# A change to a kernel

A Trainium2 kernel in raw Bass. Each change is traced through the code before it is run; then its result is given, and at the end why.

## The inputs

From the reference program:

~~~python
kernel_name = 'mk_macaron_d1_jaxref_r8_9a9d88'
~~~

The reference program's inputs, by name, type and shape:

~~~text
L0_attn_X: float32 [16, 256, 256]
L0_attn_Wq: float32 [256, 512]
L0_attn_Wk: float32 [256, 256]
L0_attn_Wv: float32 [256, 256]
L0_attn_Wo: float32 [512, 256]
L0_ffn_w_norm: float32 [256]
L0_ffn_w_router: float32 [256, 32]
L0_ffn_w_gate: float32 [32, 256, 176]
L0_ffn_w_up: float32 [32, 256, 176]
L0_ffn_w_down: float32 [32, 176, 256]
L0_ffn_sw_gate: float32 [256, 704]
L0_ffn_sw_up: float32 [256, 704]
L0_ffn_sw_down: float32 [704, 256]
L0_ffn_w_shared_gate: float32 [256, 1]
~~~

## The kernel

This version passes the check below. Parts that the changes do not touch are left out, as marked.

~~~python
from contextlib import ExitStack
import numpy as np
import concourse.bass as bass
from concourse import mybir
P = 128
F32 = mybir.dt.float32
F32R = mybir.dt.float32r
BF16 = mybir.dt.bfloat16
I32 = mybir.dt.int32
U32 = mybir.dt.uint32
ALU = mybir.AluOpType
ACT = mybir.ActivationFunctionType
AX = mybir.AxisListType
SEQS, SEQ, C = 16, 256, 256
T = SEQS * SEQ
KC = C // P
HEADS, KV_HEADS, HD = 16, 8, 32
REP = HEADS // KV_HEADS
E, TOPK, FE = 32, 4, 176
FS = 704
CAP = 128
LN_EPS, RMS_EPS = 1e-5, 1e-6
BLK = 512
NB = T // BLK
TJ = BLK // P
MT = 6
LAST = FS - 5 * P
GU = 2 * MT - 1
RW = E + 2
PAD = P
# ... lines 31 to 37 left out
HELD_X = 4
ZW = C + E
TILES = T // P
# ... lines 41 to 43 left out
class Stage:
    def __init__(self, signals):
        self.signals = signals
# ... lines 47 to 53 left out
def split_matmul(nc, out, w_hi, w_lo, x_hi, x_lo, first, last):
    nc.tensor.matmul(out, w_hi, x_hi, start=first, stop=False)
    nc.tensor.matmul(out, w_lo, x_hi, start=False, stop=False)
    return nc.tensor.matmul(out, w_hi, x_lo, start=False, stop=last)
class SharedWeights:
    def __init__(self, nc, m, ins, sb, sem):
        self.ins, self.m, self.nc = ins, m, nc
# ... lines 61 to 104 stand in the diff
        dve.wait_ge(self.down_hi_made, 1)
        for hi, lo, raw in self.down_splits:
            dve.tensor_tensor(lo, raw, hi.bitcast(F32), ALU.subtract).then_inc(self.lo_made, 1)
        dve.tensor_copy(self.m.down_lo[LAST:P, MT - 1, :], self.m.zeros[LAST:P, 0:C]).then_inc(self.lo_made, 1)
class AttentionWeights:
    def __init__(self, nc, m, ins, sb, sem):
        self.ins, self.m = ins, m
# ... lines 112 to 114 left out
        self.loaded = sem("attention_loaded")
        self.hi_made = sem("attention_hi_made")
        self.splits = []
    def list_splits(self):
        m = self.m
        for k in range(KC):
            for group in range(2):
                for r in range(REP):
                    q = self.q[:, k, :].rearrange("p (g j r d) -> p g r j d", g=2, r=REP, d=HD)[:, group, r]
                    n = REP * group + r
                    hi = m.qk_hi[:, k, n, :].rearrange("p (j d) -> p j d", d=HD)
                    lo = m.qk_lo[:, k, n, :].rearrange("p (j d) -> p j d", d=HD)
# ... lines 127 to 130 left out
    def load_tables(self, sp):
# ... lines 132 to 138 left out
        for dst, src in loads:
            sp.dma_start(dst, src).then_inc(self.loaded, 16)
        self.n_loads = len(loads) + 3
    def load_projections(self, sp):
        for dst, name in ((self.q, "Wq"), (self.k, "Wk"), (self.v, "Wv")):
            sp.dma_start(dst[:], self.ins[name].rearrange("(k p) n -> p k n", p=P)).then_inc(self.loaded, 16)
    def high_part(self, act, n):
        if n == 0:
            act.wait_ge(self.loaded, 16 * self.n_loads)
        hi, lo, raw = self.splits[n]
        act.copy(hi, raw).then_inc(self.hi_made, 1)
    def low_part(self, dve, n):
        hi, lo, raw = self.splits[n]
        dve.wait_ge(self.hi_made, n + 1)
        dve.tensor_tensor(lo, raw, hi.bitcast(F32), ALU.subtract)
class Front:
    def __init__(self, nc, m, src, sb, sem):
        self.m, self.src = m, src
# ... lines 157 to 161 left out
        self.half = sb("half", [P, 2, TJ], F32)
# ... lines 163 to 175 left out
    def load(self, sp, b, q):
        sp.dma_start(self.x[:, q], self.src[bass.ds(b * BLK, BLK), :].rearrange("(j p) c -> p j c", p=P)
                     ).then_inc(self.x_loaded[q], 16)
    def step(self, dve, ins, apart=False):
# ... lines 180 to 185 left out
    def statistics(self, dve, b, q, n):
        dve.wait_ge(self.x_loaded[q], 16 * (n + 1))
        for j in range(TJ):
            ins = dve.bn_stats(self.stats[:, j, :], self.x[:, q, j, :])
        self.step(dve, ins, apart=True)
        for j in range(TJ):
            ins = dve.bn_aggr(self.moments[:, q, j, :], self.stats[:, j, :])
        self.step(dve, ins)
        var, var_in = self.moments[:, q, :, 1], self.var_in
        self.step(dve, dve.tensor_scalar(var_in[:, q, 0, :], var, LN_EPS, None, ALU.add))
        self.step(dve, dve.reciprocal(var_in[:, q, 1, :], var_in[:, q, 0, :]))
        self.step(dve, dve.tensor_tensor(var_in[:, q, 1, :], var_in[:, q, 1, :], var, ALU.mult))
        dve.tensor_scalar(var_in[:, q, 1, :], var_in[:, q, 1, :], RMS_EPS, None, ALU.add).then_inc(self.vars_ready, 1)
    def scales(self, pool, b, q):
        pool.wait_ge(self.vars_ready, b + 1)
        pool.tensor_tensor(self.rstd[:, q], self.var_in[:, q], self.m.neg_half[:], ALU.pow).then_inc(self.rstd_ready, 1)
        pool.tensor_scalar(self.back[:, q], self.moments[:, q, :, 0], -1.0, None, ALU.mult)
        pool.wait_ge(self.rstd_ready, b + 1)
        pool.tensor_tensor(self.z_scale[:, q], self.rstd[:, q, 0], self.rstd[:, q, 1], ALU.mult)
        pool.tensor_scalar(self.half[:, q], self.rstd[:, q, 0], 0.5, None, ALU.mult).then_inc(self.factors_ready, 1)
        pool.wait_ge(self.factors_ready, b + 1)
# ... lines 207 to 288 stand in the diff
        def sb(name, shape, dt, scope=ctx):
            return scope.enter_context(nc.sbuf_tensor(f"{name}_{tag}", shape, dt))
        def psum(name, shape):
            return ctx.enter_context(nc.psum_tensor(f"{name}_{tag}", shape, F32))
        signals = []
        begun = {}
        def sem(name, total=0):
            if name not in m.shared:
                m.shared[name] = (nc.alloc_semaphore(name=name), total)
                signals.append(m.shared[name][0])
                begun[signals[-1]] = 0
            else:
                begun[m.shared[name][0]] = m.shared[name][1]
            return m.shared[name][0]
        def reached(engine, signal, value):
            engine.wait_ge(signal, begun.get(signal, 0) + value)
# ... lines 305 to 309 left out
        LEAD = 18
# ... lines 311 to 319 left out
        gathered_rows = sb("rows", [P, HELD_ROWS, ZW], F32)
# ... lines 321 to 326 left out
        weights, attention_weights = None, None
        with ExitStack() as until_routed:
# ... lines 329 to 333 left out
            if attention_next:
                weights = SharedWeights(nc, m, ins, lambda name, shape, dt: sb(name, shape, dt, until_routed), sem)
# ... lines 336 to 348 left out
        base = sb("base", [P, HELD_X, TJ, C], F32)
# ... lines 350 to 369 left out
        silu = sb("silu", [P, 2, BLK], F32)
        act_gu = sb("act_gu", [P, 2, BLK], F32)
        a_hi = sb("a_hi", [P, MT, BLK], F32R)
# ... lines 373 to 380 stand in the diff
        base = [base[:, n] for n in range(HELD_X)] + [base_fourth[:]]
        back = [x[:, 0], x[:, 1], spare[:, 0], spare[:, 1]]
        zT = [psum(f"zT{k}", [P, BLK]) for k in range(KC)]
        small = psum("small", [P, BLK])
        logits = small[:, 0:TJ * RW].rearrange("p (j e) -> p j e", e=RW)
        upto = small[:, 256:256 + P]
# ... lines 387 to 417 left out
        gu_ready = sem("gu_ready", GU * NB)
        silu_ready = sem("silu_ready", MT * NB)
        prod_ready = sem("prod_ready", MT * NB)
        a_hi_ready = sem("a_hi_ready", MT * NB)
        a_lo_ready = sem("a_lo_ready", MT * NB)
# ... lines 423 to 456 left out
        def pieces_beside(e):
            first = LEAD + 2 * e + e // 2
# ... lines 459 to 479 left out
        def make_z(r, pieces=range(TJ)):
# ... lines 481 to 484 left out
            for j in pieces:
                nc.scalar.activation(z[:, q, j, :], x[:, q, j, :], ACT.Identity, bias=front.z_shift[:, q, j:j + 1],
                                     scale=front.z_scale[:, q, j:j + 1]).then_inc(z_ready, 1)
        def x_hi_parts(r):
# ... lines 489 to 491 left out
            for k in range(KC):
                reached(act, zT_ready, r * KC + k + 1)
                nc.scalar.activation(x_hi[h][:, k, :], zT[k][:], ACT.Copy, scale=m.w_norm[:, k:k + 1]).then_inc(hi_ready, 1)
        def x_lo_parts(r):
            for k in range(KC):
                reached(dve, hi_ready, r * KC + k + 1)
                dve.scalar_tensor_tensor(out=x_lo[held(r)][:, k, :], in0=zT[k][:], scalar=m.w_norm[:, k:k + 1],
                                         in1=x_hi[held(r)][:, k, :].bitcast(F32), op0=ALU.mult,
                                         op1=ALU.subtract).then_inc(lo_ready, 1)
        def input_split(pe):
            reached(pe, lo_ready, KC)
        def on_sync(sp, before, following):
# ... lines 504 to 511 left out
            def store_z(r):
                reached(sp, z_ready, TJ * (r + 1))
                sp.dma_start(block_rows(m.z_rows, r)[:, :, 0:C], z[:, r % 2]).then_inc(z_stored[r % 2], 16)
            def store_probs(r):
                reached(sp, probs_ready, r + 1)
                sp.dma_start(block_rows(m.z_rows, r)[:, :, C:ZW], probs[:, r % 2]).then_inc(probs_stored[r % 2], 16)
            def store_base(r):
                reached(sp, base_ready, TJ * (r + 1))
                sp.dma_start(block_rows(acc, r), base[held(r)]).then_inc(base_stored, 16)
            def store_out(b):
# ... lines 522 to 525 left out
                sp.dma_start(block_rows(acc, b), base[held(b)]).then_inc(out_stored[held(b)], 16)
# ... lines 527 to 544 left out
            def load_down(e):
                sp.dma_start(w_down[:, e % HELD_W, :, :], ins["w_down"][e].rearrange("(p k) n -> p k n", k=2)
                             ).then_inc(w_down_loaded[e % HELD_W], 16)
            def slot(b, f, r, s):
# ... lines 549 to 558 left out
                store_counts(r)
                if r == NB - 1:
                    load_ranks()
                if s is not None and s + 1 < NB:
# ... lines 563 to 568 stand in the diff
            if before:
                before.wait_stored(sp)
            if attention_weights:
                attention_weights.load_tables(sp)
# ... lines 573 to 579 left out
            for e in range(HELD_W):
                load_gate_up(e)
                load_down(e)
            for e in range(HELD_W, E):
# ... lines 584 to 586 left out
                load_down(e)
# ... lines 588 to 606 left out
        def on_gpsimd(pool, before, following):
            def make_base(r):
                q = r % 2
                reached(pool, front.scales_ready, r + 1)
                if MERGED <= r < NB - 1:
                    reached(pool, out_stored[held(r)], 16)
                for j in range(TJ):
                    pool.tensor_scalar(base[held(r)][:, j, :], x[:, q, j, :], front.base_scale[:, q, j:j + 1],
                                       front.base_shift[:, q, j:j + 1], ALU.mult, ALU.add).then_inc(base_ready, 1)
            def gather(e):
# ... lines 617 to 619 left out
                pool.indirect_dma_start(
                    out=gathered_rows[:, n, :], out_offset=None, in_=m.z_rows,
                    in_offset=bass.IndirectOffsetOnAxis(ap=slots[:, e:e + 1], axis=0),
                    bounds_check=last_row, oob_is_err=False).then_inc(gathered[n], 16)
            def add(e):
                at_least(pool, added, 16 * e)
                reached(pool, y_scaled, e + 1)
                pool.indirect_dma_start(
                    out=acc, out_offset=bass.IndirectOffsetOnAxis(ap=slots[:, e:e + 1], axis=0),
# ... lines 629 to 634 stand in the diff
            for r in range(1, NB - 2):
                if r > 1 or not before:
                    front.scales(pool, r, r % 2)
                make_base(r)
                if weights and r == 1:
                    weights.high_down(pool)
            for r in range(NB - 2, NB):
                front.scales(pool, r, r % 2)
            for r in range(NB - 2, NB):
                make_base(r)
            for q in range(2):
                reached(pool, z_stored[q], 16 * (NB // 2))
# ... lines 647 to 652 stand in the diff
            for e in range(E):
                add(e)
                if e + HELD_ROWS < E:
                    gather(e + HELD_ROWS)
        def on_tensor(pe, before, following):
            def turn_logits(r):
                reached(pe, lT_taken, r + 1)
                at_least(pe, counted, r)
                for j in range(TJ):
                    last = nc.tensor.transpose(logits[:, j, :], logitsT[0:RW, j * P:(j + 1) * P], m.ident[0:RW, 0:RW])
                last.then_inc(logits_ready, 1)
            def count(r):
                reached(pe, chosen_ready, r + 1)
                for j in range(TJ):
                    at = slice(j * E, (j + 1) * E)
                    for k in range(TOPK):
                        last = nc.tensor.matmul(upto[at, :], chosen[:, j * TOPK + k, :], m.upto[:], start=k == 0,
                                                stop=k == TOPK - 1)
                last.then_inc(pos_ready, 1)
            def tile_starts():
                reached(pe, counted, NB)
                reached(pe, rank_loaded, 16 * 4)
                nc.tensor.matmul(starts, m.earlier[:], rank[:, :, P - 1], start=True, stop=True).then_inc(starts_ready, 1)
            def find(r):
                reached(pe, in_tile_ready, 1)
                at_least(pe, lists_ready, r if r > 4 else r - 1)
                for n in range(4):
                    g, e = divmod(r * 4 + n, E8)
                    at = slice(g * TILES, (g + 1) * TILES)
                    last = nc.tensor.matmul(listed(r)[:, n, :], in_tile[at, e, :], rank[at, e, :], start=True, stop=True)
                last.then_inc(listed_ready, 1)
# ... lines 684 to 690 stand in the diff
                    elif (c - behind) % 2 == 0:
                        reached(pe, silu_ready, b * MT + (c - behind) // 2 + 1)
                    else:
                        reached(pe, prod_ready, b * MT + (c - behind) // 2 + 1)
                last = split_matmul(nc, gu_bank(b, c)[:], m.gu_hi[:, k, c, :], m.gu_lo[:, k, c, :],
# ... lines 696 to 698 left out
            def down_proj(b, j, mts):
                bank = down_bank(b, j)
                if mts[0] == 0:
# ... lines 702 to 707 left out
                    if weights and b == 0 and j == 0:
                        reached(pe, weights.lo_made, weights.total)
                at = slice(j * P, (j + 1) * P)
# ... lines 711 to 812 left out
            def turn_products(e):
                reached(pe, prod_done, e + 1)
                reached(pe, xT_copied, min(e + 2, E))
                for k in range(2):
                    last = nc.tensor.transpose(prodT_ps[:, k, :], prod[:, e % 2, k:FE:2], m.ident[:])
# ... lines 818 to 825 left out
                for k in range(2):
                    last = nc.tensor.matmul(y_ps, prodT[:, e % 2, k, :], w_down[:, n, k, :], start=k == 0, stop=k == 1)
                last.then_inc(y_ready, 1)
# ... lines 829 to 835 stand in the diff
                slot(b, *ROUTES[b])
            lead()
            turn_rows(0)
# ... lines 839 to 854 left out
        def on_scalar(act, before, following):
            def take_logits(r):
                reached(act, lT_ready, r + 1)
                at_least(act, logits_ready, r)
                nc.scalar.copy(logitsT[0:RW, :], zT[0][0:RW, :]).then_inc(lT_taken, 1)
            def exponentials(r):
# ... lines 861 to 865 left out
                nc.scalar.activation(warm[:], m.w_norm[:, 0:1], ACT.Silu).then_inc(warmed, 1)
            def silu_of(b, mt):
# ... lines 868 to 872 left out
                else:
                    nc.scalar.activation(silu[LAST:P, mt % 2, :], bank[0:LAST, :], ACT.Silu).then_inc(silu_ready, 1)
            def a_hi_part(b, mt):
# ... lines 876 to 878 left out
                nc.scalar.copy(a_hi[rows_, mt, :], act_gu[rows_, mt % 2, :]).then_inc(a_hi_ready, 1)
# ... lines 880 to 929 left out
            def followup(p):
                if p < LAST_PIECE:
                    b, i = piece_of(p)
                    if i < GU * HALVES and i % 4 == 1:
# ... lines 934 to 945 left out
                at_least(act, added, 16 * (e - HELD_Y + 1))
                nc.scalar.activation(y[:, e % HELD_Y, :], y_ps, ACT.Copy,
                                     scale=gathered_rows[:, e % HELD_ROWS, C + e:C + e + 1]).then_inc(y_scaled, 1)
# ... lines 949 to 958 stand in the diff
            for b in range(1, MERGED):
                slot(b, *ROUTES[b])
            for p in range(0, LEAD):
# ... lines 962 to 974 left out
        def on_vector(dve, before, following):
            def step(ins_, apart=False):
                front.step(dve, ins_, apart)
            def statistics(r):
                if r < NB:
                    front.statistics(dve, r, r % 2, r // 2)
# ... lines 981 to 1011 left out
            def take_counts(r):
                reached(dve, pos_ready, r + 1)
                at_least(dve, counts_stored[r % 2], 16 * (r // 2))
                dve.tensor_copy(counts[:, r % 2, :], upto).then_inc(counted, 1)
# ... lines 1016 to 1026 left out
            def list_tiles():
# ... lines 1028 to 1030 left out
                dve.tensor_copy(rank[:, :, P - 1], m.tile_f[:].to_broadcast([P, E8])).then_inc(in_tile_ready, 1)
            def list_experts(r):
# ... lines 1033 to 1042 left out
                dve.scalar_tensor_tensor(out=slots[:, r * 4:(r + 1) * 4], in0=token[:, s], scalar=-float(P),
                                         in1=local[:, s], op0=ALU.add, op1=ALU.add).then_inc(lists_ready, 1)
# ... lines 1045 to 1055 left out
            def a_lo_part(b, mt):
                reached(dve, a_hi_ready, b * MT + mt + 1)
                if mt < MT - 1:
                    dve.tensor_tensor(a_lo[:, mt, :], act_gu[:, mt % 2, :], a_hi[:, mt, :].bitcast(F32),
                                      ALU.subtract).then_inc(a_lo_ready, 1)
                else:
                    dve.tensor_tensor(a_hi[LAST:P, mt, :], act_gu[0:LAST, mt % 2, :], a_hi[0:LAST, mt, :].bitcast(F32),
                                      ALU.subtract).then_inc(a_lo_ready, 1)
            def outputs(b, half):
# ... lines 1065 to 1072 left out
                for j in (2 * half, 2 * half + 1):
                    if b < MERGED or b == NB - 1:
                        under = base[h] if b < MERGED else back[b - MERGED]
                        dve.scalar_tensor_tensor(out=base[h][:, j, :], in0=down_bank(b, j), scalar=half_gate[:, b, j:j + 1],
                                                 in1=under[:, j, :], op0=ALU.mult, op1=ALU.add).then_inc(out_ready, 1)
# ... lines 1078 to 1080 left out
            def combine(b):
                reached(dve, reloaded[b - MERGED], 16)
                dve.tensor_tensor(base[held(b)], base[held(b)], back[b - MERGED], ALU.add).then_inc(combined, 1)
# ... lines 1084 to 1162 left out
            def followup(p):
# ... lines 1164 to 1168 left out
                if 1 <= p <= LAST_PIECE:
# ... lines 1170 to 1177 left out
                    for half in range(2):
                        if i == ends[half]:
                            outputs(b, half)
            def copy_rows(e):
                reached(dve, xT_ready, e + 1)
                at_least(dve, gu_done, e - 1)
                for k in range(KC):
                    last = dve.tensor_scalar(xT[:, e % 2, k, :], xT_ps[:, k, :], m.w_norm_pairs[:, k:k + 1], None,
# ... lines 1186 to 1192 left out
                reached(dve, prodT_ready, e + 1)
                at_least(dve, y_ready, e - 1)
                dve.tensor_copy(prodT[:, e % 2], prodT_ps).then_inc(prodT_copied, 1)
# ... lines 1196 to 1205 stand in the diff
            lead()
            copy_rows(0)
            for e in range(E):
                if e + 1 < E:
                    copy_rows(e + 1)
                first, *middle, last_piece = pieces_beside(e)
                followup(first)
# ... lines 1213 to 1233 left out
        stage.on_sync, stage.on_gpsimd, stage.on_tensor = on_sync, on_gpsimd, on_tensor
        stage.on_scalar, stage.on_vector = on_scalar, on_vector
        stage.two_banks_taken, stage.all_banks_taken = two_banks_taken, all_banks_taken
        stage.turn, stage.make_z, stage.x_hi_parts, stage.x_lo_parts = turn, make_z, x_hi_parts, x_lo_parts
        stage.front, stage.input_split = front, input_split
        return stage
def attention(nc, m, src, dst, before):
    ctx = ExitStack()
    with ctx:
        def sb(name, shape, dt):
            return ctx.enter_context(nc.sbuf_tensor(f"{name}_at", shape, dt))
        def psum(name, shape):
            return ctx.enter_context(nc.psum_tensor(f"{name}_at", shape, F32))
        signals = []
        def sem(name):
            signals.append(nc.alloc_semaphore(name=f"{name}_at"))
            return signals[-1]
        QT = SEQ // P
# ... lines 1252 to 1254 left out
        JH = 4
# ... lines 1256 to 1330 left out
        sp, pe, act, pool, dve = nc.sync, nc.tensor, nc.scalar, nc.gpsimd, nc.vector
        def load_norm(sp, b):
            q = b % HELD
            at_least(sp, stored[q], 16 * (b // HELD))
            sp.dma_start(xn[:, q], seq_rows(src, b)).then_inc(xn_loaded[q], 16)
# ... lines 1336 to 1346 left out
        def project(b, q, n, halves=(0, 1)):
# ... lines 1348 to 1353 left out
            for c in halves:
                for k in range(KC):
# ... lines 1356 to 1359 left out
                    else:
                        at = slice(c * P, (c + 1) * P)
# ... lines 1362 to 1392 left out
        def denominators(b, g):
            pe.wait_ge(summed, b * GROUPS + g + 1)
            at_least(pe, den_taken, b * GROUPS + g)
            for of_both in (False, True):
                for j in range(JH):
                    if of_both:
                        weights = both[:, g, j]
                    else:
                        weights = probs[:, QT * g, j].rearrange("p (r s) -> p r s", r=REP)[:, :, 0:P]
                    at = slice(of_both * P, (of_both + 1) * P)
# ... lines 1403 to 1405 left out
        def output(b):
# ... lines 1407 to 1409 left out
            for t in range(QT):
                for g in range(GROUPS):
                    if t == 0 and g == 1:
                        pe.wait_ge(y_lo_ready, b * GROUPS + GROUPS)
                    for r in range(REP):
                        at = slice(r * SEQ + t * P, r * SEQ + (t + 1) * P)
# ... lines 1416 to 1419 left out
        def tensor_slot(b, q, behind=True, ahead=True, further=True, following=None):
# ... lines 1421 to 1458 left out
        def aT_hi_part(b):
            act.wait_ge(aT_ready, b + 1)
            at_least(act, piece_ready, 4 * b)
            nc.scalar.copy(aT_hi[:], pj[0][:]).then_inc(aT_hi_ready, 1)
        def copy_v(b, q):
            act.wait_ge(piece_ready, 4 * b + 4)
            at_least(act, pv_done, UNITS * (b - 1))
            nc.scalar.copy(v[:, q], pj[PIECE_BANK[3]][:]).then_inc(v_copied, 1)
# ... lines 1467 to 1478 left out
        def take_values(b, g):
# ... lines 1480 to 1483 left out
            nc.scalar.copy(pv_sb[:, g, :], pv[:]).then_inc(taken, 1)
        def y_hi_part(b, g):
            act.wait_ge(y_ready, b * GROUPS + g + 1)
            at_least(act, out_ready, b)
            nc.scalar.copy(y_hi[:, g, :], y[:, g, :]).then_inc(y_hi_ready, 1)
        def scalar_slot(b, q, held, behind=True, ahead=True, further=True, following=None):
# ... lines 1490 to 1516 left out
        def root(b):
            pool.wait_ge(var_ready, b + 1)
            at_least(pool, a_ready, b)
            pool.tensor_tensor(rstd[:], var_in[:], m.neg_half[:, 0, 0:QT], ALU.pow).then_inc(rstd_ready, 1)
# ... lines 1521 to 1528 left out
        def rope_sum(b, q, n):
            c = 2 * ((n - 1) % PIECES)
            pool.wait_ge(sin_done, b * PIECES + n + 1)
            pool.tensor_tensor(roped[:, q, c:c + 2, :], by_cos[:, n], by_sin[:, n], ALU.add).then_inc(roped_ready, 1)
        def causal(b, u):
# ... lines 1534 to 1536 left out
            pool.affine_select(out=diag, in_=diag, compare_op=ALU.is_ge, fill=m.zero_reg, base=0,
                               pattern=[[0, JH], [0, REP], [1, P]], channel_multiplier=-1).then_inc(probs_ready, 1)
# ... lines 1539 to 1556 left out
        def statistics(b):
            q = b % HELD
            at_least(dve, shift_ready, b)
            dve.wait_ge(xn_loaded[q], 16 * (b // HELD + 1))
            for t in range(QT):
                ins = dve.bn_stats(stats[:, t, :], xn[:, q, t, :])
            ins.then_inc(stat, 1)
            wait_apart(dve, stat, b * 2 + 1, marks)
            for t in range(QT):
                ins = dve.bn_aggr(moments[:, t, :], stats[:, t, :])
            ins.then_inc(stat, 1)
            dve.wait_ge(stat, b * 2 + 2)
            dve.tensor_scalar(var_in[:], moments[:, :, 1], LN_EPS, None, ALU.add).then_inc(var_ready, 1)
        def aT_lo_part(b):
            dve.wait_ge(aT_hi_ready, b + 1)
            dve.tensor_tensor(aT_lo[:], pj[0][:], aT_hi[:].bitcast(F32), ALU.subtract).then_inc(aT_lo_ready, 1)
# ... lines 1573 to 1579 left out
        def add_tiles(b, g):
# ... lines 1581 to 1584 left out
            first = probs[:, QT * g].rearrange("p j (r s) -> p j r s", r=REP)[:, :, :, P:SEQ]
# ... lines 1586 to 1606 left out
        def vector_slot(b, following=None):
            behind, ahead, further = b > 0, b + 1 < SEQS, b + 2 < SEQS
# ... lines 1609 to 1705 left out
        def on_sync(sp, before, following):
            for b in range(SEQS):
                if b == SEQS - 4:
                    for n in range(2 * BLK // SEQ):
                        sp.wait_ge(stored[n], 16)
                    for n in range(2):
                        following.front.load(sp, n, n)
                store(b)
                if b + HELD < SEQS:
                    load_norm(sp, b + HELD)
        def on_tensor(pe, before, following):
            before.two_banks_taken(pe)
            tensor_slot(0, 0, behind=False)
            with pe.Fori(0, SEQS // 2 - 2) as i:
                for q in range(2):
                    tensor_slot(i * 2 + (q + 1), 1 - q)
            tensor_slot(SEQS - 3, 1)
            tensor_slot(SEQS - 2, 0, further=False)
            tensor_slot(SEQS - 1, 1, ahead=False, further=False, following=following)
        def on_scalar(act, before, following):
            scalar_slot(0, 0, 2, behind=False)
            nc.scalar.copy(o_hi[:], m.o[:]).then_inc(o_hi_ready, 1)
            with act.Fori(0, (SEQS - 4) // HELD) as i:
                for n in range(1, HELD + 1):
                    scalar_slot(i * HELD + n, n % 2, (n + 2) % HELD)
            scalar_slot(SEQS - 3, 1, (SEQS - 1) % HELD)
            scalar_slot(SEQS - 2, 0, 0, further=False, following=following)
            scalar_slot(SEQS - 1, 1, 0, ahead=False, further=False, following=following)
        def on_gpsimd(pool, before, following):
            m.zero_reg = pool.to_reg(0.0)
            root(0)
            root(1)
            for n in range(PIECES):
                rope_sin(0, n)
                rope_sum(0, 0, n)
            gpsimd_slot(0, 0)
            with pool.Fori(0, SEQS // 2 - 2) as i:
                for q in range(2):
                    gpsimd_slot(i * 2 + (q + 1), 1 - q)
            gpsimd_slot(SEQS - 3, 1)
            gpsimd_slot(SEQS - 2, 0, further=False, following=following)
            gpsimd_slot(SEQS - 1, 1, ahead=False, further=False, following=following)
        def on_vector(dve, before, following):
            vector_slot(0)
            dve.wait_ge(o_hi_ready, 1)
            dve.tensor_tensor(o_lo[:], m.o[:], o_hi[:].bitcast(F32), ALU.subtract).then_inc(o_lo_ready, 1)
            for b in range(1, SEQS - 2):
                vector_slot(b)
            for b in range(SEQS - 2, SEQS):
                vector_slot(b, following)
# ... lines 1756 to 1763 left out
        stage.on_sync, stage.on_gpsimd, stage.on_tensor = on_sync, on_gpsimd, on_tensor
        stage.on_scalar, stage.on_vector = on_scalar, on_vector
        return stage
def build(nc, ins, out):
    m = Memory()
    ctx = ExitStack()
    with ctx:
        def sb(name, shape, dt):
            return ctx.enter_context(nc.sbuf_tensor(name, shape, dt))
        m.gu_hi = sb("gu_hi", [P, KC, GU, P], F32R)
        m.gu_lo = sb("gu_lo", [P, KC, GU, P], F32R)
        m.down_hi = sb("down_hi", [P, MT, C], F32R)
        m.down_lo = sb("down_lo", [P, MT, C], F32R)
        m.router_hi = sb("router_hi", [P, KC, P], F32R)
        m.router_lo = sb("router_lo", [P, KC, P], F32R)
# ... lines 1779 to 1783 left out
        m.w_norm = sb("w_norm", [P, KC], F32)
        m.w_norm_pairs = sb("w_norm_pairs", [P, KC], F32)
        m.zeros = sb("zeros", [P, ZW], F32)
        m.cos = sb("cos", [P, SEQ], F32)
        m.sin = sb("sin", [P, SEQ], F32)
        m.ident = sb("ident", [P, P], F32)
        m.upto = sb("upto", [P, P], BF16)
        m.earlier = sb("earlier", [P, P], BF16)
        m.slot_f = sb("slot_f", [P, P], F32)
        m.part_f = sb("part_f", [P, 1], F32)
        m.pad_f = sb("pad_f", [P, 1], F32)
        m.tile_f = sb("tile_f", [P, 1], F32)
        m.ones_f = sb("ones_f", [P, HD], F32)
        m.neg_half = sb("neg_half", [P, 2, TJ], F32)
        m.iota_e = sb("iota_e", [P, E], F32)
        m.z_rows = nc.dram_tensor("z_rows", [T + PAD, ZW], F32, kind="Internal").ap()
        m.counts = nc.dram_tensor("counts", [TILES, E, P], BF16, kind="Internal").ap()
        m.acc1 = nc.dram_tensor("acc1", [T + PAD, C], F32, kind="Internal").ap()
        m.x2 = nc.dram_tensor("x2", [T, C], F32, kind="Internal").ap()
        m.acc2 = out
        m.shared = {}
        def run(*stages):
            in_order = list(zip(stages, (None, *stages), (*stages[1:], None)))
            with nc.Block() as block:
                @block.sync
                def _(sp):
                    for stage, before, following in in_order:
                        stage.on_sync(sp, before, following)
                @block.gpsimd
                def _(pool):
                    for stage, before, following in in_order:
                        stage.on_gpsimd(pool, before, following)
                @block.tensor
                def _(pe):
                    for stage, before, following in in_order:
                        stage.on_tensor(pe, before, following)
                @block.scalar
                def _(act):
                    for stage, before, following in in_order:
                        stage.on_scalar(act, before, following)
                @block.vector
                def _(dve):
                    for stage, before, following in in_order:
                        stage.on_vector(dve, before, following)
        def tools(stack, signals, tag):
            def sem(name):
                signals.append(nc.alloc_semaphore(name=f"{name}_{tag}"))
                return signals[-1]
            return lambda name, shape, dt: stack.enter_context(nc.sbuf_tensor(f"{name}_{tag}", shape, dt)), sem
        fronts = Stage([])
        with ExitStack() as first:
            front = Front(nc, m, ins["X"], *tools(first, fronts.signals, "f1"))
            ffn_before = ffn(nc, m, "1", m.acc1, front, ins, attention_next=True)
        with ExitStack() as second:
            front = Front(nc, m, m.x2, *tools(second, fronts.signals, "f2"))
# ... lines 1839 to 1854 left out
def kernel(**inputs):
# ... lines 1856 to 1861 left out
    ins = {name: nc.dram_tensor(f"in_{name}", a.shape, mybir.dt.from_np(a.dtype), kind="ExternalInput").ap()
# ... lines 1863 to 1867 left out
~~~

## The check

Each version is built for the chip and then run in the instruction-level simulator with its race detector on. The run must end, and the outputs must be finite and agree with the reference within bounds. A version can fail by a data race, a semaphore race, a deadlock, NaN or inf, wrong values, a read of memory that it has not written, or a refusal by the build. The simulator fills memory that was never written with NaN and refuses most reads of bytes that still belong to an earlier tile.

## Change 1, to the kernel above

~~~diff
--- before.py
+++ after.py
@@ -61,44 +61,43 @@
         self.gate = sb("raw_gate", [P, KC, FS], F32)
         self.up = sb("raw_up", [P, KC, FS], F32)
         self.down = sb("raw_down", [P, MT, C], F32)
-        self.gu_loaded = sem("raw_gu_loaded")
+        self.gate_loaded = sem("raw_gate_loaded")
+        self.up_loaded = sem("raw_up_loaded")
         self.down_loaded = sem("raw_down_loaded")
         self.hi_made = sem("shared_hi_made")
         self.down_hi_made = sem("shared_down_hi_made")
         self.lo_made = sem("shared_lo_made")
         self.gu_splits, self.down_splits = [], []
-        g, u = self.gate[:], self.up[:]
-        for c in range(GU):
-            mt = c // 2
-            if mt < MT - 1:
-                src = (g, u)[c % 2][:, :, mt * P:(mt + 1) * P]
-                self.gu_splits.append((m.gu_hi[:, :, c, :], m.gu_lo[:, :, c, :], src))
-            else:
-                for half, src in enumerate((g, u)):
-                    at = slice(half * LAST, (half + 1) * LAST)
-                    self.gu_splits.append((m.gu_hi[:, :, c, at], m.gu_lo[:, :, c, at], src[:, :, mt * P:FS]))
+        for half, raw in enumerate((self.gate[:], self.up[:])):
+            for mt in range(MT - 1):
+                c = 2 * mt + half
+                self.gu_splits.append((m.gu_hi[:, :, c, :], m.gu_lo[:, :, c, :], raw[:, :, mt * P:(mt + 1) * P]))
+            at = slice(half * LAST, (half + 1) * LAST)
+            self.gu_splits.append((m.gu_hi[:, :, GU - 1, at], m.gu_lo[:, :, GU - 1, at], raw[:, :, (MT - 1) * P:FS]))
         self.down_splits.append((m.down_hi[:, 0:MT - 1, :], m.down_lo[:, 0:MT - 1, :], self.down[:, 0:MT - 1, :]))
         self.down_splits.append((m.down_hi[0:LAST, MT - 1, :], m.down_lo[0:LAST, MT - 1, :],
                                  self.down[0:LAST, MT - 1, :]))
         self.gu_total = len(self.gu_splits)
         self.total = self.gu_total + len(self.down_splits) + 1
     def load_gate(self, sp):
-        sp.dma_start(self.gate[:], self.ins["sw_gate"].rearrange("(k p) f -> p k f", p=P)).then_inc(self.gu_loaded, 16)
-    def load_rest(self, sp):
-        sp.dma_start(self.up[:], self.ins["sw_up"].rearrange("(k p) f -> p k f", p=P)).then_inc(self.gu_loaded, 16)
+        sp.dma_start(self.gate[:], self.ins["sw_gate"].rearrange("(k p) f -> p k f", p=P)).then_inc(self.gate_loaded, 16)
+    def load_up(self, sp):
+        sp.dma_start(self.up[:], self.ins["sw_up"].rearrange("(k p) f -> p k f", p=P)).then_inc(self.up_loaded, 16)
+    def load_down(self, sp):
         sp.dma_start(self.down[:, 0:MT - 1, :], self.ins["sw_down"][0:(MT - 1) * P, :].rearrange("(c p) n -> p c n", p=P)
                      ).then_inc(self.down_loaded, 16)
         for at in (slice(0, LAST), slice(LAST, P)):
             sp.dma_start(self.down[at, MT - 1, :], self.ins["sw_down"][(MT - 1) * P:FS, :]).then_inc(self.down_loaded, 16)
-    def high_gate_up(self, act):
-        act.wait_ge(self.gu_loaded, 32)
-        for hi, lo, raw in self.gu_splits:
+    def high_gate_up(self, act, first, behind):
+        act.wait_ge(self.gate_loaded if behind <= MT else self.up_loaded, 16)
+        for hi, lo, raw in self.gu_splits[first:behind]:
             act.copy(hi, raw).then_inc(self.hi_made, 1)
     def high_down(self, pool):
         pool.wait_ge(self.down_loaded, 48)
         pool.tensor_copy(self.m.down_hi[:], self.down[:]).then_inc(self.down_hi_made, 1)
-    def low_gate_up(self, dve):
-        for n, (hi, lo, raw) in enumerate(self.gu_splits):
+    def low_gate_up(self, dve, first, behind):
+        for n in range(first, behind):
+            hi, lo, raw = self.gu_splits[n]
             dve.wait_ge(self.hi_made, n + 1)
             dve.tensor_tensor(lo, raw, hi.bitcast(F32), ALU.subtract).then_inc(self.lo_made, 1)
     def low_down(self, dve):
@@ -207,82 +206,85 @@
         pool.tensor_tensor(self.z_shift[:, q], self.back[:, q], self.z_scale[:, q], ALU.mult)
         pool.tensor_tensor(self.base_shift[:, q], self.back[:, q], self.half[:, q], ALU.mult)
         pool.tensor_scalar(self.base_scale[:, q], self.half[:, q], 1.0, None, ALU.add).then_inc(self.scales_ready, 1)
-def setup(nc, m, ins, front, weights, scratch):
-    ctx = ExitStack()
-    with ctx:
-        def sem(name):
-            return ctx.enter_context(nc.semaphore(name))
-        raw_router = scratch[:, 0, 0:KC * P].rearrange("p (k n) -> p k n", k=KC)
-        zeros = m.zeros
-        whole = scratch[:, 1, :].bitcast(I32)
-        iota_i, slot_i = whole[:, 0:E], whole[:, P:2 * P]
-        part_i, tile_i = whole[:, 2 * P:2 * P + 1], whole[:, 3 * P:3 * P + 1]
-        tile_made = sem("tile_made")
-        loaded = sem("setup_loaded")
-        made = sem("setup_made")
-        cleared = sem("setup_cleared")
-        hi_made = sem("setup_hi_made")
-        with nc.Block() as block:
-            @block.sync
-            def _(sp):
-                sp.wait_ge(made, 1)
-                sp.dma_start(raw_router[:, :, 0:E], ins["w_router"].rearrange("(k p) n -> p k n", p=P)).then_inc(loaded, 16)
-                sp.dma_start(raw_router[:, :, E:E + 1], ins["w_sgate"].rearrange("(k p) n -> p k n", p=P),
-                             allow_slow_non_contiguous=True).then_inc(loaded, 16)
-                for k in range(KC):
-                    sp.dma_start(m.w_norm[:, k:k + 1], ins["w_norm"][k * P:(k + 1) * P].rearrange("(p a) -> p a", a=1),
-                                 allow_slow_non_contiguous=True).then_inc(loaded, 16)
-                sp.dma_start(m.w_norm_pairs[:], ins["w_norm"].rearrange("(p k) -> p k", k=KC)).then_inc(loaded, 16)
-                front.load(sp, 0, 0)
-                weights.load_gate(sp)
-                front.load(sp, 1, 1)
-                weights.load_rest(sp)
-                sp.wait_ge(made, 2)
-                for rows in (m.z_rows, m.acc1, m.acc2):
-                    sp.dma_start(rows[T:T + PAD, :], zeros[:, 0:rows.shape[1]]).then_inc(cleared, 16)
-                sp.wait_ge(cleared, 3 * 16)
-                sp.wait_ge(loaded, (3 + KC) * 16)
-            @block.gpsimd
-            def _(pool):
-                pool.memset(raw_router, 0.0).then_inc(made, 1)
-                pool.memset(zeros[:], 0.0).then_inc(made, 1)
-                pool.iota(iota_i, [[1, E]], base=0, channel_multiplier=0).then_inc(made, 1)
-                pool.iota(slot_i, [[1, P]], base=0, channel_multiplier=0).then_inc(made, 1)
-                pool.iota(part_i, [[0, 1]], base=0, channel_multiplier=1).then_inc(made, 1)
-                pool.memset(m.ident[:], 0.0).then_inc(made, 1)
-                pool.memset(m.upto[:], 1.0).then_inc(made, 1)
-                pool.memset(m.earlier[:], 0.0).then_inc(made, 1)
-                pool.memset(m.neg_half[:], -0.5).then_inc(made, 1)
-                pool.memset(m.ones_f[:], 1.0).then_inc(made, 1)
-                pool.wait_ge(made, 10)
-                for g in range(4):
-                    at = slice(g * TILES, (g + 1) * TILES)
-                    pool.memset(m.earlier[at, at], 1.0).then_inc(made, 1)
-                pool.wait_ge(made, 14)
-                pool.affine_select(out=m.ident[:], in_=m.ident[:], compare_op=ALU.not_equal, fill=1.0, base=0,
-                                   pattern=[[-1, P]], channel_multiplier=1)
-                pool.affine_select(out=m.upto[:], in_=m.upto[:], compare_op=ALU.is_ge, fill=0.0, base=0,
-                                   pattern=[[1, P]], channel_multiplier=-1)
-                pool.affine_select(out=m.earlier[:], in_=m.earlier[:], compare_op=ALU.is_gt, fill=0.0, base=0,
-                                   pattern=[[1, P]], channel_multiplier=-1)
-                front.scales(pool, 0, 0)
-            @block.scalar
-            def _(act):
-                act.wait_ge(loaded, (3 + KC) * 16)
-                act.copy(m.router_hi[:], raw_router).then_inc(hi_made, 1)
-            @block.vector
-            def _(dve):
-                dve.wait_ge(made, 5)
-                dve.tensor_copy(m.iota_e[:], iota_i)
-                dve.tensor_copy(m.slot_f[:], slot_i)
-                dve.tensor_copy(m.part_f[:], part_i)
-                dve.tensor_scalar(m.pad_f[:], part_i, T + 1.0, None, ALU.add)
-                dve.tensor_scalar(tile_i, part_i, TILES - 1, None, ALU.bitwise_and).then_inc(tile_made, 1)
-                dve.wait_ge(tile_made, 1)
-                dve.tensor_scalar(m.tile_f[:], tile_i, 1.0, None, ALU.add)
-                dve.wait_ge(hi_made, 1)
-                dve.tensor_tensor(m.router_lo[:], raw_router, m.router_hi[:].bitcast(F32), ALU.subtract)
-                front.statistics(dve, 0, 0, 0)
+def setup(nc, m, ins, front, weights, scratch, sem):
+    raw_router = scratch[:, 0, 0:KC * P].rearrange("p (k n) -> p k n", k=KC)
+    zeros = m.zeros
+    whole = scratch[:, 1, :].bitcast(I32)
+    iota_i, slot_i = whole[:, 0:E], whole[:, P:2 * P]
+    part_i, tile_i = whole[:, 2 * P:2 * P + 1], whole[:, 3 * P:3 * P + 1]
+    tile_made = sem("tile_made")
+    loaded = sem("setup_loaded")
+    made = sem("setup_made")
+    cleared = sem("setup_cleared")
+    hi_made = sem("setup_hi_made")
+    constants = sem("constants")
+    router_made = sem("router_made")
+    def on_sync(sp):
+        sp.wait_ge(made, 1)
+        sp.dma_start(raw_router[:, :, 0:E], ins["w_router"].rearrange("(k p) n -> p k n", p=P)).then_inc(loaded, 16)
+        sp.dma_start(raw_router[:, :, E:E + 1], ins["w_sgate"].rearrange("(k p) n -> p k n", p=P),
+                     allow_slow_non_contiguous=True).then_inc(loaded, 16)
+        for k in range(KC):
+            sp.dma_start(m.w_norm[:, k:k + 1], ins["w_norm"][k * P:(k + 1) * P].rearrange("(p a) -> p a", a=1),
+                         allow_slow_non_contiguous=True).then_inc(loaded, 16)
+        sp.dma_start(m.w_norm_pairs[:], ins["w_norm"].rearrange("(p k) -> p k", k=KC)).then_inc(loaded, 16)
+        front.load(sp, 0, 0)
+        weights.load_gate(sp)
+        front.load(sp, 1, 1)
+        weights.load_up(sp)
+        weights.load_down(sp)
+        sp.wait_ge(made, 2)
+        for rows in (m.z_rows, m.acc1, m.acc2):
+            sp.dma_start(rows[T:T + PAD, :], zeros[:, 0:rows.shape[1]]).then_inc(cleared, 16)
+    def on_gpsimd(pool):
+        pool.memset(raw_router, 0.0).then_inc(made, 1)
+        pool.memset(zeros[:], 0.0).then_inc(made, 1)
+        pool.iota(iota_i, [[1, E]], base=0, channel_multiplier=0).then_inc(made, 1)
+        pool.iota(slot_i, [[1, P]], base=0, channel_multiplier=0).then_inc(made, 1)
+        pool.iota(part_i, [[0, 1]], base=0, channel_multiplier=1).then_inc(made, 1)
+        pool.memset(m.ident[:], 0.0).then_inc(made, 1)
+        pool.memset(m.upto[:], 1.0).then_inc(made, 1)
+        pool.memset(m.earlier[:], 0.0).then_inc(made, 1)
+        pool.memset(m.neg_half[:], -0.5).then_inc(made, 1)
+        pool.memset(m.ones_f[:], 1.0).then_inc(made, 1)
+        pool.wait_ge(made, 10)
+        for g in range(4):
+            at = slice(g * TILES, (g + 1) * TILES)
+            pool.memset(m.earlier[at, at], 1.0).then_inc(made, 1)
+        pool.wait_ge(made, 14)
+        pool.affine_select(out=m.ident[:], in_=m.ident[:], compare_op=ALU.not_equal, fill=1.0, base=0,
+                           pattern=[[-1, P]], channel_multiplier=1).then_inc(constants, 1)
+        pool.affine_select(out=m.upto[:], in_=m.upto[:], compare_op=ALU.is_ge, fill=0.0, base=0,
+                           pattern=[[1, P]], channel_multiplier=-1).then_inc(constants, 1)
+        pool.affine_select(out=m.earlier[:], in_=m.earlier[:], compare_op=ALU.is_gt, fill=0.0, base=0,
+                           pattern=[[1, P]], channel_multiplier=-1).then_inc(constants, 1)
+        front.scales(pool, 0, 0)
+    def on_scalar(act):
+        act.wait_ge(loaded, (3 + KC) * 16)
+        act.copy(m.router_hi[:], raw_router).then_inc(hi_made, 1)
+    def on_vector(dve):
+        dve.wait_ge(made, 5)
+        dve.tensor_copy(m.iota_e[:], iota_i)
+        dve.tensor_copy(m.slot_f[:], slot_i)
+        dve.tensor_copy(m.part_f[:], part_i)
+        dve.tensor_scalar(m.pad_f[:], part_i, T + 1.0, None, ALU.add)
+        dve.tensor_scalar(tile_i, part_i, TILES - 1, None, ALU.bitwise_and).then_inc(tile_made, 1)
+        dve.wait_ge(tile_made, 1)
+        dve.tensor_scalar(m.tile_f[:], tile_i, 1.0, None, ALU.add)
+        dve.wait_ge(hi_made, 1)
+        dve.tensor_tensor(m.router_lo[:], raw_router, m.router_hi[:].bitcast(F32), ALU.subtract).then_inc(router_made, 1)
+        front.statistics(dve, 0, 0, 0)
+    def on_tensor(pe):
+        pe.wait_ge(constants, 3)
+    def router_split(pe):
+        pe.wait_ge(router_made, 1)
+    def rows_cleared(pool):
+        pool.wait_ge(cleared, 3 * 16)
+    begin = Stage([])
+    begin.on_sync, begin.on_gpsimd, begin.on_tensor = on_sync, on_gpsimd, on_tensor
+    begin.on_scalar, begin.on_vector = on_scalar, on_vector
+    begin.router_split, begin.rows_cleared = router_split, rows_cleared
+    return begin
 def ffn(nc, m, tag, acc, front, ins, attention_next=False):
     ctx = ExitStack()
     with ctx:
@@ -373,8 +375,7 @@
         a_lo = sb("a_lo", [P, MT - 1, BLK], F32R)
         rank = sb("rank", [P, E8, P], BF16)
         absent = sb("absent", [P, 2, 4], F32)
-        if attention_next:
-            setup(nc, m, ins, front, weights, act_gu)
+        begin = setup(nc, m, ins, front, weights, act_gu, sem) if attention_next else None
         spare = w_gu[:].rearrange("p n a k f -> p (n a k f)")[:, 0:2 * TJ * C].rearrange("p (q j c) -> p q j c", q=2, j=TJ)
         x_hi = [x_hi[:, n] for n in range(HELD_X - 1)] + [x_hi_third[:], x_hi_fourth[:]]
         x_lo = [x_lo[:, n] for n in range(HELD_X - 1)] + [x_lo_third[:], x_lo_fourth[:]]
@@ -563,6 +564,8 @@
                     store_z(s + 1)
                 store_probs(r)
                 store_out(b)
+            if begin:
+                begin.on_sync(sp)
             store_z(0)
             load_x(2)
             store_z(1)
@@ -629,6 +632,8 @@
                     in_=y[:, e % HELD_Y, :], in_offset=None, compute_op=ALU.add,
                     bounds_check=last_row, oob_is_err=True).then_inc(added, 16)
             last_row = pool.to_reg(T + PAD - 1)
+            if begin:
+                begin.on_gpsimd(pool)
             if before:
                 before.last_output(pool)
             make_base(0)
@@ -647,6 +652,8 @@
                 reached(pool, probs_stored[q], 16 * (NB // 2))
             for b in range(MERGED):
                 reached(pool, out_stored[held(b)], 16)
+            if begin:
+                begin.rows_cleared(pool)
             for e in range(HELD_ROWS):
                 gather(e)
             reached(pool, base_stored, 16 * (NB - MERGED))
@@ -684,7 +691,7 @@
             def gate_up(b, c, k):
                 if k == 0:
                     if weights and b == 0:
-                        reached(pe, weights.lo_made, c + 1 if c < GU - 1 else weights.gu_total)
+                        reached(pe, weights.lo_made, MT + c // 2 + 1)
                     behind = 3 if b < MERGED else 2
                     if c < behind:
                         at_least(pe, prod_ready, MT * b)
@@ -829,7 +836,9 @@
             if before:
                 slot_behind(*ROUTES[0])
             else:
+                begin.on_tensor(pe)
                 turn(0)
+                begin.router_split(pe)
                 router(0)
                 slot(0, *ROUTES[0])
             for b in range(1, MERGED):
@@ -949,10 +958,12 @@
             if before:
                 slot_behind(*ROUTES[0])
             else:
+                begin.on_scalar(act)
+                weights.high_gate_up(act, 0, MT)
                 make_z(0)
+                weights.high_gate_up(act, MT, MT + 3)
                 x_hi_parts(0)
-                if weights:
-                    weights.high_gate_up(act)
+                weights.high_gate_up(act, MT + 3, 2 * MT)
                 take_logits(0)
                 make_z(1)
                 slot(0, *ROUTES[0])
@@ -1196,10 +1207,12 @@
             if before:
                 slot_behind(*ROUTES[0])
             else:
+                begin.on_vector(dve)
+                weights.low_gate_up(dve, 0, MT)
                 statistics(1)
+                weights.low_gate_up(dve, MT, MT + 3)
                 x_lo_parts(0)
-                if weights:
-                    weights.low_gate_up(dve)
+                weights.low_gate_up(dve, MT + 3, 2 * MT)
                 slot(0, *ROUTES[0])
             for b in range(1, MERGED):
                 slot(b, *ROUTES[b])
~~~

### Trace

1. Hunks, in order.
 - SharedWeights: `gu_loaded` becomes `gate_loaded` and `up_loaded`; `gu_splits` is listed gate first, then up; `load_rest` becomes `load_up` and `load_down`; the high and low passes take a range.
 - setup: its own `nc.Block()` goes. Its parts become per-engine functions; its semaphores come from ffn's `sem`; `constants` and `router_made` are new; SP's two closing waits go.
 - ffn: `begin` is made with scratch `act_gu`; SP and Pool call their parts first; Pool calls `rows_cleared` before the gathers.
 - `gate_up`: the PE wait becomes `MT + c // 2 + 1`.
 - PE, ACT, DVE: the begin parts run, and the weight split is cut into ranges 0..6, 6..9 and 9..12 among the first block's work.

2. Split order against the PE wait. With MT = 6, indices 0 to 4 are gate mt 0 to 4, index 5 is gate's last 64 columns, 6 to 10 are up, and 11 is up's last. FS - 640 = 64 = LAST, so the shapes agree and chunk GU - 1 = 10 gets columns 0:64 and 64:128.
 - c = 0 reads gate 0 (count 1) and waits for 7.
 - c = 1 reads up 0 at index 6 and waits for 6 + 0 + 1 = 7, exact.
 - c = 5 reads up 2 at index 8 and waits for 9, exact.
 - c = 9 reads index 10 and waits for 11.
 - c = 10 reads indices 5 and 11 and waits for 12.
 All counts suffice. `lo_made` is raised by DVE alone, in index order, and VectorE is a strict FIFO per the Trainium skill's PSUM page. `low_down` shares the semaphore; its call is in unprinted lines. The printed low passes reach 12 before `slot(0)`. `self.total` stays 12 + 2 + 1 = 15.

3. Load waits. `self.gate_loaded if behind <= MT else self.up_loaded`: range (0, 6) takes gate, while (6, 9) and (9, 12) take up. Each semaphore gets one DMA of 16, and the wait is for 16. The DMA page says only the full increment shows that the data landed, and this is the full increment. `down_loaded` still gets three times 16 and Pool waits for 48.

4. Does ACT, DVE, PE and Pool order close a cycle? ACT: router copy, high 0..6, `make_z(0)`, high 6..9, `x_hi_parts(0)`, high 9..12, `take_logits(0)`. DVE: constants, router_lo, statistics(0), low 0..6, statistics(1), low 6..9, `x_lo_parts(0)`, low 9..12.
 - The router copy needs only SP's loads, which need `made` 1 and 2 from Pool's first memsets.
 - `make_z(0)` needs Pool's `front.scales(pool, 0, 0)`, which needs DVE's statistics(0), after `hi_made` from the router copy, earlier on ACT.
 - Low 0..6 needs high 0..6, ahead of `make_z(0)` on ACT.
 - Low 6..9 needs high 6..9, before `x_hi_parts(0)`, which needs `turn(0)` on PE, which needs z and `constants`.
 - `x_lo_parts(0)` needs `x_hi_parts(0)`. Router(0) then has its operands, and `take_logits(0)` follows high 9..12.
 - `make_z(1)` needs statistics(1), which lies ahead of low 6..9 on DVE, and Pool's scales(1).
 Every arrow points to earlier work. Pool's `high_down` waits on SP loads issued in the begin part, so nothing waits in a ring.

5. What did the removed barrier order? The constants, one at a time.
 - `m.ident`, `m.upto`, `m.earlier`: written by the three `affine_select`s, each with an increment; PE waits for all 3 in `pe.wait_ge(constants, 3)` before `turn(0)`. The Pool instructions before them are behind `made` 14, as the GPSIMD page requires where a different core's write is concerned.
 - `router_hi` and `router_lo`: `router_made` follows DVE's wait on `hi_made`, so PE's one wait covers both.
 - `w_norm`, `w_norm_pairs`: 3 + KC = 5 loads, 80. ACT waits for 80 before its copy. DVE reads them after `hi_made`, so transitively behind the loads.
 - `zeros`: second increment of `made`. DVE's read in `low_down` lies behind its `made` 5, and SP waits for 2.
 - `neg_half`, `ones_f`: covered by Pool's wait for 10 and 14; other engines come later through `constants` or Pool's increments.

6. DVE's own constants. A same-engine read after write needs a semaphore on VectorE per the Trainium skill's VectorE page. `iota_e`, `slot_f`, `part_f` and `pad_f` precede the `tile_made` increment, which DVE waits on. `tile_f` carries no increment. It is read in `list_tiles`, long after DVE has waited on its own later increments in `front.step` during statistics(0); in a FIFO those stand for the earlier write too. Readers on other engines, if any, are unprinted.

7. Is `act_gu` overwritten while it is still scratch? Raw_router is read by ACT's copy (before `hi_made`) and by DVE's `router_lo`; `whole` is read by DVE alone. Its later contents are the products that `a_hi_part` copies. The product instruction is unprinted; by `gu_ready` it comes after `gate_up` on PE, which waits for `lo_made` of at least 7. That increment is issued by DVE after `router_lo` and all the iota reads. Whichever engine writes the product, it therefore comes behind every scratch access. Pool's iotas and memset are behind `made` 5, which DVE awaited. The router DMAs are behind ACT's 80.

8. The pad rows. SP's own wait for `cleared` is gone. Rows T to T + PAD of `z_rows` are read by `gather`, and of `acc` by `add`, both on Pool after `rows_cleared`, with 48 = 3 times 16. `acc2`'s pad is touched in the second ffn by the same Pool queue, later. The stores of blocks 0 to NB - 1 touch other rows. `zeros` has no later printed writer.

9. `x`: `front.load` of q = 0 and q = 1 is waited for by DVE in `statistics`; ACT and Pool read x behind `scales_ready`, which follows `vars_ready`. `load_x(2)` into q = 0 has its waits in unprinted lines, unchanged by the diff.

10. Raw weights live in `until_routed`, so later buffers may share their bytes. The loads into those buffers, at `load_gate_up(e)`, sit behind unprinted lines 573 to 579. The diff leaves the total of `lo_made` at 15, so a wait on `weights.total` keeps its meaning.

11. Names and semaphores. `sem` exists when `setup` is called and takes a default total. The second ffn has `begin = None`, and its branches go by `before`, so `begin.on_tensor` is reached only in the first. `weights` is set there, so the dropped `if weights` is harmless. Eight more semaphores stay allocated (five kept from setup, two new, one from the split), against the 256 on the core, of which some are reserved; the total is unprinted. `made` is raised by Pool alone, and `constants`, `loaded` and `cleared` are awaited at full count, so no wait can be met by rival increments. Operands keep engine and memory; nothing newly touches PSUM.

12. Weighing. No printed line gives a fault. The riskiest new access is PE's first read of the identity and router weights without the barrier; `pe.wait_ge(constants, 3)` and `pe.wait_ge(router_made, 1)` close it. The remaining doubt is in unprinted readers of the constants, the reuse of the raw weights' space and the semaphore total. The forecast is a pass.

Verdict before the run: it passes the check (chance of passing: 84 in 100).

### Result

The version passed the check. It also gave the right result on a Trainium2 chip.

## Why change 1 passed

A near version failed with a semaphore race:

~~~text
SemaphoreRace: Activation (I-7049) waits for semaphore $108 raw_gu_loaded >= 16, which can be met by SP (I-59) (incremented it to 16) and also by SP (I-61) (incremented it to 32): on hardware the wait may pass after either.
~~~

From that version to this one:

~~~diff
--- before.py
+++ after.py
@@ -62,5 +62,6 @@
         self.up = sb("raw_up", [P, KC, FS], F32)
         self.down = sb("raw_down", [P, MT, C], F32)
-        self.gu_loaded = sem("raw_gu_loaded")
+        self.gate_loaded = sem("raw_gate_loaded")
+        self.up_loaded = sem("raw_up_loaded")
         self.down_loaded = sem("raw_down_loaded")
         self.hi_made = sem("shared_hi_made")
@@ -80,7 +81,7 @@
         self.total = self.gu_total + len(self.down_splits) + 1
     def load_gate(self, sp):
-        sp.dma_start(self.gate[:], self.ins["sw_gate"].rearrange("(k p) f -> p k f", p=P)).then_inc(self.gu_loaded, 16)
+        sp.dma_start(self.gate[:], self.ins["sw_gate"].rearrange("(k p) f -> p k f", p=P)).then_inc(self.gate_loaded, 16)
     def load_up(self, sp):
-        sp.dma_start(self.up[:], self.ins["sw_up"].rearrange("(k p) f -> p k f", p=P)).then_inc(self.gu_loaded, 16)
+        sp.dma_start(self.up[:], self.ins["sw_up"].rearrange("(k p) f -> p k f", p=P)).then_inc(self.up_loaded, 16)
     def load_down(self, sp):
         sp.dma_start(self.down[:, 0:MT - 1, :], self.ins["sw_down"][0:(MT - 1) * P, :].rearrange("(c p) n -> p c n", p=P)
@@ -89,5 +90,5 @@
             sp.dma_start(self.down[at, MT - 1, :], self.ins["sw_down"][(MT - 1) * P:FS, :]).then_inc(self.down_loaded, 16)
     def high_gate_up(self, act, first, behind):
-        act.wait_ge(self.gu_loaded, 16 if behind <= MT else 32)
+        act.wait_ge(self.gate_loaded if behind <= MT else self.up_loaded, 16)
         for hi, lo, raw in self.gu_splits[first:behind]:
             act.copy(hi, raw).then_inc(self.hi_made, 1)
~~~

The place most easily broken is the early high pass, which must start on the gate weights while the up weights may still be arriving. `act.wait_ge(self.gate_loaded if behind <= MT else self.up_loaded, 16)` keeps it right: each semaphore receives exactly one DMA, and 16 is that DMA's full increment. Range 0 to 6 reads only `self.gate`; ranges 6 to 9 and 9 to 12 read only `self.up`.

The near version put both loads on `gu_loaded` and waited for 16 on the early range. The message names Activation I-7049 and the rival increments of SP I-59 (to 16) and SP I-61 (to 32). These are likely the DMAs of `load_gate` and `load_up`.

The deciding rule stands in the message and, more sharply, on the DMA page. With two DMAs in flight on one semaphore, a wait for 16 can be filled by early engine completions of the second, so parts of `gate` could be read stale. No chip run of the near version is shown.

In the passing kernel before the change `act.wait_ge(self.gu_loaded, 32)` asked for the sum of both DMAs, so sharing was harmless.

For PE's constants and router weights and for the pad rows, the removed block's ordering is carried by `pe.wait_ge(constants, 3)`, `pe.wait_ge(router_made, 1)` and `pool.wait_ge(cleared, 3 * 16)`.

The trace in hindsight. The forecast was right. Step 3 decided it: one DMA of 16 per semaphore and a wait for the full 16. Step 12 instead ranked PE's first read of the identity and router weights as riskiest; that was closed too.

Step 4 is false in "SP's loads, which need `made` 1 and 2": the router loads come after `sp.wait_ge(made, 1)` only, and `sp.wait_ge(made, 2)` stands after them, before the pad-row stores. The finding of no cycle is unaffected.

Recounted and right: waits 7, 7, 9, 11 and 12, loads 80, total 15, eight more semaphores. Steps 6, 7, 9 and 10 lean on left-out lines; the pass settles for the simulator the doubts about unprinted readers, reused space and the semaphore total.

To carry over. When a wait for the sum of several DMAs is cut into earlier, partial waits, check that each partial wait has a semaphore that only the DMA it needs increments, or that every other increment of it is ordered after the wait or after the increments that the wait counts.
